# A change to a kernel

A Trainium2 kernel in raw Bass. Each change is traced through the code before it is run; then its result is given, and at the end why.

## The inputs

From the reference program:

~~~python
kernel_name = 'mk_adaln_d1_jaxref_r8_5775f3'
_drawn_inputs = setup_inputs
def setup_inputs(seed: int=0):
    np.random.seed(seed)
    _w = jnp.asarray
    def _L0_attn_setup():
        import jax, jax.numpy as jnp
        import numpy as np
        DT = 1.0
        N_HEAD = 16
        key = jax.random.key(seed)
        ks = jax.random.split(key, 10)
        B, T, D = (2, 256, 128)
        s = 1.0 / np.sqrt(D)
        return {'x': jax.random.normal(ks[0], (B, T, D), dtype=jnp.float32), 'Wq': jax.random.uniform(ks[1], (D, D), jnp.float32, -s, s), 'bq': jnp.zeros((D,), jnp.float32), 'Wk': jax.random.uniform(ks[2], (D, D), jnp.float32, -s, s), 'bk': jnp.zeros((D,), jnp.float32), 'Wv': jax.random.uniform(ks[3], (D, D), jnp.float32, -s, s), 'bv': jnp.zeros((D,), jnp.float32), 'Wo': jax.random.uniform(ks[4], (D, D), jnp.float32, -s, s), 'bo': jnp.zeros((D,), jnp.float32), 'alpha': jnp.float32(0.01)}
    _L0_attn_in = _L0_attn_setup()
    def _L0_ffn_setup():
        import jax, jax.numpy as jnp
        import numpy as np
        B, S, D = (2, 256, 128)
        E, K, F = (16, 2, 64)
        FS = 128
        key = jax.random.key(seed)
        ks = jax.random.split(key, 8)
        def w(k, shape, fan_in):
            return jax.random.normal(k, shape, jnp.float32) / np.sqrt(fan_in).astype(np.float32)
        return {'x': jax.random.normal(ks[0], (B, S, D), jnp.float32), 'Wr': w(ks[1], (D, E), D), 'Wg': w(ks[2], (E, D, F), D), 'Wu': w(ks[3], (E, D, F), D), 'Wd': w(ks[4], (E, F, D), F), 'Sg': w(ks[5], (D, FS), D), 'Su': w(ks[6], (D, FS), D), 'Sd': w(ks[7], (FS, D), FS)}
    _L0_ffn_in = _L0_ffn_setup()
    _L0_c = _w((lambda *s: np.random.randn(*s).astype(np.float32) * 0.05)(8, 128))
    _L0_wmod = _w((lambda *s: np.random.randn(*s).astype(np.float32) * 0.05)(128, 6 * 128) * 128 ** (-0.5))
    _d = {'L0_attn_x': _L0_attn_in['x'], 'L0_attn_Wq': _L0_attn_in['Wq'], 'L0_attn_bq': _L0_attn_in['bq'], 'L0_attn_Wk': _L0_attn_in['Wk'], 'L0_attn_bk': _L0_attn_in['bk'], 'L0_attn_Wv': _L0_attn_in['Wv'], 'L0_attn_bv': _L0_attn_in['bv'], 'L0_attn_Wo': _L0_attn_in['Wo'], 'L0_attn_bo': _L0_attn_in['bo'], 'L0_attn_alpha': _L0_attn_in['alpha'], 'L0_ffn_Wr': _L0_ffn_in['Wr'], 'L0_ffn_Wg': _L0_ffn_in['Wg'], 'L0_ffn_Wu': _L0_ffn_in['Wu'], 'L0_ffn_Wd': _L0_ffn_in['Wd'], 'L0_ffn_Sg': _L0_ffn_in['Sg'], 'L0_ffn_Su': _L0_ffn_in['Su'], 'L0_ffn_Sd': _L0_ffn_in['Sd'], 'L0_c': _L0_c, 'L0_wmod': _L0_wmod}
    _x0 = _d['L0_attn_x']
    _d['L0_attn_x'] = jax.random.normal(jax.random.fold_in(jax.random.key(seed), 1), (8, 256, 128), dtype=_x0.dtype)
    del _x0
    return _d
def setup_inputs(seed=0):
    import zlib
    import numpy as np
    out = dict(_drawn_inputs(seed))
    spreads = {'L0_attn_bq': (0.0, 0.8),
     'L0_attn_bk': (0.0, 0.8),
     'L0_attn_bv': (0.0, 0.564),
     'L0_attn_bo': (0.0, 0.313)}
    factors = {'L0_attn_Wq': 8.0,
     'L0_attn_Wk': 8.0,
     'L0_attn_Wv': 8.0,
     'L0_attn_Wo': 3.802,
     'L0_ffn_Wr': 3.323,
     'L0_ffn_Wg': 3.324,
     'L0_ffn_Wu': 3.144,
     'L0_ffn_Wd': 3.139}
    for name, (base, spread) in spreads.items():
        noise = np.random.default_rng([zlib.crc32(name.encode()), seed]).standard_normal(out[name].shape)
        drawn = base * np.exp(spread * noise) if base else spread * noise
        out[name] = jnp.asarray(drawn.astype(out[name].dtype))
    for name, factor in factors.items():
        out[name] = (out[name] * factor).astype(out[name].dtype)
    return out
~~~

## The kernel

This version passes the check below. Parts that the changes do not touch are left out, as marked.

~~~python
from contextlib import ExitStack
import numpy as np
import concourse.bass as bass
from concourse import mybir
F32 = mybir.dt.float32
F32R = mybir.dt.float32r
BF16 = mybir.dt.bfloat16
ALU = mybir.AluOpType
ACT = mybir.ActivationFunctionType
AX_X = mybir.AxisListType.X
P = 128
NB, SEQ, D = 8, 256, 128
HEADS, HD = 16, 8
E, FE, FS = 16, 64, 128
EPS = 1e-5
CHUNK = 512
NCHUNK = NB * SEQ // CHUNK
TT = CHUNK // P
BPC = CHUNK // SEQ
QUAD = 4
NG = HEADS // QUAD
STEPS = BPC * HEADS
QUADS = STEPS // QUAD
SLOTS = 4
VW, VD = 32, 9
NU = E * FE // P + FS // P
ROUTED = NU - 1
STACK = SLOTS * 16
PAIR = QUAD // 2
# ... lines 30 to 42 stand in the diff
GA_IN, SB_IN, CB_IN, GB_IN = range(2, 6)
def build(nc, x, x_t, c_t, w_first, v_first, w_attn, vecs, alpha, w_r, w_gu, w_d, w_mod, lag, ident, out):
    x_v = x.rearrange("(n p) d -> p n d", p=P)
    cw_dram = nc.dram_tensor("cw_dram", [NCHUNK, E, CHUNK], F32)
    with ExitStack() as ctx:
        def sb(name, shape, dt=F32):
            return ctx.enter_context(nc.sbuf_tensor(name, shape, dt))
        def sem(name):
            return ctx.enter_context(nc.semaphore(name))
        id_f = sb("id_f", [P, P])
        decay = sb("decay", [P, BPC, SEQ])
# ... lines 54 to 64 left out
        wmod_sb = sb("wmod_sb", [P, 6, D])
        ct_sb, silu_c = sb("ct_sb", [P, NB]), sb("silu_c", [P, NB])
        mod_t = sb("mod_t", [P, 6, NB])
        gate_s, gate_m = sb("gate_s", [P, 2, NB]), sb("gate_m", [P, 2, NB])
        bo2, ga_bo = sb("bo2", [P, 1]), sb("ga_bo", [P, NB])
# ... lines 70 to 75 left out
        xt = wgu_sb[:].rearrange("p u h d -> p (u h d)")[:, 0:NB * SEQ]
# ... lines 77 to 83 left out
        qk_st = sb("qk_st", [P, 2, NG, CHUNK], F32R)
        v_one = sb("v_one", [P, 2, TT * HEADS * VW + 16])
        sc = sb("sc", [P, RING, BPC, SEQ])
        mx = sb("mx", [P, RING, BPC])
        pr = sb("pr", [P, RING, BPC, SEQ])
# ... lines 89 to 91 left out
        rsum = sb("rsum", [P, TT * QUAD, 2])
        attn = sb("attn", [P, TT * QUAD, NG, HD])
        attn_t = sb("attn_t", [P, CHUNK])
        lg = sb("lg", [P, TT, E + 8])
        top8 = sb("top8", [P, TT, 8])
        struck = sb("struck", [P, TT, E + 8])
        ex, rz, zs = sb("ex", [P, TT, E]), sb("rz", [P, TT]), sb("zs", [P, TT])
        cw = sb("cw", [P, TT, E])
        cw_t = sb("cw_t", [E, CHUNK])
        cwb = sb("cwb", [P, ROUTED, CHUNK])
        act_hi = sb("act_hi", [P, FR, CHUNK], F32R)
# ... lines 103 to 112 stand in the diff
            "at_done at_ok wo_done rt_ok rx_done x2_ok stats2_ok mv2_ok vare2_ok rstd2_ok nmean2_ok nmr2_ok xn2_ok ln2t_done "
            "h2t_ok h2hi_ok h2lo_ok r_done lg_ok top_ok fill_ok ls_ok struck_ok ex_ok zs_ok rz_ok em_ok "
            "cw_ok cwt_done cwt_ok cw_out "
            "gate_done up_done silu_done mul_done act_ok ahi_ok alo_ok down_done "
            "y_added alo_last").split()}
        s_st = [sem(f"stacked{g}") for g in range(NG)]
        s_cwb = [sem(f"cwb_in{u}") for u in range(ROUTED)]
        s_xt = [sem(f"ld_xt{c}") for c in range(NCHUNK)]
        s_out = sem("out_written")
        block = ctx.enter_context(nc.Block())
# ... lines 123 to 130 left out
        def turn_bank(i, n):
            if i * STEPS + n < NCHUNK * STEPS - PAIR:
                return ps_t[n % PAIR]
# ... lines 134 to 139 left out
        def _(sp):
            def load(ap, dram, done):
                sp.dma_start(ap, dram).then_inc(s[done], 16)
            load(x_all[:, 0:BPC, :], x_v[:, 0:BPC, :], "ld_x0")
            load(ct_sb[:], c_t, "ld_ct")
            load(wmod_sb[:, SA:CA1 + 1, :], w_mod[:, SA:CA1 + 1, :], "ld_mod")
            load(id_f[:], ident, "ld_id")
            load(x_all[:, BPC:TT, :], x_v[:, BPC:TT, :], "ld_x0b")
            load(wf_sb[:], w_first, "ld_first")
            load(decay[:], lag, "ld_decay")
            load(wmod_sb[:, GA_IN:, :], w_mod[:, GA_IN:, :], "ld_mod_b")
            load(wa_sb[:], w_attn, "ld_attn")
            load(x_all[:, TT:, :], x_v[:, TT:, :], "ld_x")
# ... lines 153 to 169 left out
                if c:
                    sp.wait_ge(s["mul_done"], (c - 1) * ROUTED + u + 1)
                for k in range(2):
                    e = 2 * u + k
                    sp.dma_start(cwb[k * FE:k * FE + FE, u, :],
                                 cw_dram[c, e:e + 1, :].to_broadcast([FE, CHUNK])).then_inc(s_cwb[u], 16)
            def out_of(c):
                cols = slice(c * CHUNK, c * CHUNK + CHUNK)
                sp.dma_start(out[:, cols], xt[:, cols]).then_inc(s_out, 16)
            for c in range(NCHUNK):
# ... lines 180 to 186 stand in the diff
                    sp.wait_ge(s["wlo_ok"], 2 * k + 2)
                    cols = slice(k * CHUNK, k * CHUNK + CHUNK)
                    sp.dma_start(xt[:, cols], x_t[:, cols]).then_inc(s_xt[k], 16)
            weights_out(0)
            sp.wait_ge(s["cw_out"], 16)
            for u in range(ROUTED):
                weights_in(0, u)
            weights_out(1)
            for c in range(NCHUNK):
                for u in range(ROUTED):
# ... lines 197 to 205 left out
            for b in range(BPC):
                cols = slice((NB - BPC + b) * SEQ, (NB - BPC + b + 1) * SEQ)
# ... lines 208 to 211 left out
        def _(pool):
            nc.gpsimd.memset(nhalf[:], -0.5).then_inc(s["pool_init"], 1)
            nc.gpsimd.memset(lg[:], NEG).then_inc(s["lg_init"], 1)
            def rstd_of(c, mv_, var_, rstd_, nmean_, ready, mid, done, neg, shifted):
                pool.wait_ge(s[ready], c + 1)
                nc.gpsimd.tensor_scalar(var_[:], mv_[:, :, 1], 1.0, EPS, ALU.mult, ALU.add).then_inc(s[mid], 1)
                if c:
                    pool.wait_ge(s[shifted], c)
                nc.gpsimd.tensor_scalar(nmean_[:], mv_[:, :, 0], -1.0, None, ALU.mult).then_inc(s[neg], 1)
                pool.wait_ge(s[mid], c + 1)
                nc.gpsimd.tensor_tensor(rstd_[:], var_[:], nhalf[:], ALU.pow).then_inc(s[done], 1)
            def shift_of(c, nmean_, rstd_, nmr_, ready, mid, done):
                pool.wait_ge(s[ready], c + 1)
                pool.wait_ge(s[mid], c + 1)
                nc.gpsimd.tensor_tensor(nmr_[:], nmean_[:], rstd_[:], ALU.mult).then_inc(s[done], 1)
            def ln1(c):
                rstd_of(c, mv, var_e, rstd, nmean, "mv_ok", "vare_ok", "rstd_ok", "nmean_ok", "nmr_ok")
                shift_of(c, nmean, rstd, nmr, "rstd_ok", "nmean_ok", "nmr_ok")
# ... lines 230 to 236 left out
            def negdiff(i, q):
                for n in range(QUAD * q, QUAD * q + QUAD):
                    if i == 0 and n == QUAD + 2:
                        ln1(1)
                    pool.wait_ge(s["ttr_done"], i * STEPS + n + 1)
                    for t in range(BPC):
                        last = nc.gpsimd.tensor_scalar(sc[:, n % RING, t, :], sc[:, n % RING, t, :], -1.0,
                                                       mx[:, n % RING, t:t + 1], ALU.mult, ALU.add)
                    last.then_inc(s["nd_done"], 1)
            def biased(c):
                pool.wait_ge(s_xt[c], 16)
                pool.wait_ge(s["gabo_ok"], 1)
                for b in range(BPC):
                    at = c * BPC + b
                    last = nc.gpsimd.tensor_scalar(seq_of(c, b), seq_of(c, b), 1.0, ga_bo[:, at:at + 1], ALU.mult, ALU.add)
                last.then_inc(s["xb_ok"], 1)
            def chunk(i):
                for q in range(QUADS):
                    negdiff(i, q)
                    if q == 2 and i:
                        biased(i - 1)
                    if q == 0 and 0 < i < NCHUNK - 1:
                        ln1(i + 1)
                    if q == (4 if i == NCHUNK - 1 else 6) and i:
                        ln2(i - 1)
            def root_first(tiles_, ready, mid, done):
                pool.wait_ge(s[ready], 1)
# ... lines 264 to 277 stand in the diff
                for u in range(NU if i < NCHUNK - 1 else NU - 1):
                    pool.wait_ge(s["ahi_ok"], i * NU + u + 1)
                    nc.gpsimd.tensor_tensor(act_lo[:, (i * NU + u) % FR, :], act[:, (i * NU + u) % FR, :],
                                            act_hi[:, (i * NU + u) % FR, :].bitcast(F32), ALU.subtract).then_inc(s["alo_ok"], 1)
                    if i == 0 and u == 0:
                        biased(NCHUNK - 1)
                    if i == 0 and u == 7:
                        ln2_root(NCHUNK - 1)
                        ln2_shift(NCHUNK - 1)
        @block.scalar
        def _(act_e):
# ... lines 289 to 291 left out
            def h1(c):
                act_e.wait_ge(s["lnt_done"], c + 1)
                for b in range(BPC):
                    last = affine(h_t[:, seq_cols(b)], ps_m[:, seq_cols(b)], c * BPC + b,
                                  mod_t[:, CA1, :], mod_t[:, SA, :])
                last.then_inc(s["h_ok"], 1)
            def xn_of(c, rstd_, nmr_, dst, ready, done, tiles=range(TT)):
                act_e.wait_ge(s[ready], c + 1)
# ... lines 300 to 304 left out
            def qk_hi_of(c, i, ps):
                act_e.wait_ge(s["qk_mm"], c * 2 + i + 1)
                if c and i == 0:
                    act_e.wait_ge(s_st[NG - 1], c * STACK)
# ... lines 309 to 311 left out
            def v_take(c, ps):
                act_e.wait_ge(s["v_mm"], c + 1)
                if c > 1:
                    act_e.wait_ge(s["pv_done"], (c - 1) * QUADS)
                cells = v_one[:, c % 2, 0:TT * HEADS * VW].rearrange("p (a w) -> p a w", w=VW)
                nc.scalar.activation(cells[:, :, VD:VD + HD], ps[:].rearrange("p (a d) -> p a d", d=HD),
                                     ACT.Copy).then_inc(s["v_ok"], 1)
            def out_t(c, k):
                act_e.wait_ge(s["pv_done"], c * QUADS + 4 * k + 4)
                if 2 * c + k >= 2:
                    act_e.wait_ge(s["c_done"], 2 * c + k - 1)
                nc.scalar.activation(o_t[:, k, :], ps_o[:], ACT.Copy).then_inc(s["ot_ok"], 1)
            def exps(i, q, half):
                for n in range(QUAD * q + PAIR * half, QUAD * q + PAIR * half + PAIR):
                    act_e.wait_ge(s["t_done"], i * STEPS + n + 1)
                    if n % QUAD == 0 and (i or n >= RING):
                        act_e.wait_ge(s["pv_done"], i * QUADS + n // QUAD - 1)
                    nc.scalar.activation(pr[:, n % RING, :, :].rearrange("p a b -> p (a b)"), turn_bank(i, n)[:],
                                         ACT.Exp, scale=-1.0).then_inc(s["exp_done"], 1)
            def attn_take(c):
                act_e.wait_ge(s["at_done"], c + 1)
                nc.scalar.activation(attn_t[:], ps_m[:], ACT.Copy).then_inc(s["at_ok"], 1)
            def x2_take(c):
                act_e.wait_ge(s["rx_done"], c + 1)
                nc.scalar.activation(xs_of(c), ps_m[:].rearrange("p (t d) -> p t d", t=TT), ACT.Copy).then_inc(s["x2_ok"], 1)
            def h2(c):
                act_e.wait_ge(s["ln2t_done"], c + 1)
                if c:
                    act_e.wait_ge(s["h2lo_ok"], c)
                for b in range(BPC):
                    last = affine(h2_t[:, seq_cols(b)], ps_m[:, seq_cols(b)], c * BPC + b,
                                  mod_t[:, CB1, :], mod_t[:, SB_, :])
                last.then_inc(s["h2t_ok"], 1)
            def h2_upper(c):
                act_e.wait_ge(s["h2t_ok"], c + 1)
                nc.scalar.activation(of_chunk(h2_hi, c), h2_t[:], ACT.Copy).then_inc(s["h2hi_ok"], 1)
            def r_take(c):
                act_e.wait_ge(s["r_done"], c + 1)
                if c:
                    act_e.wait_ge(s["struck_ok"], c)
                nc.scalar.activation(lg[:, :, 0:E], ps_m[:, 0:TT * E].rearrange("p (t e) -> p t e", t=TT),
                                     ACT.Copy).then_inc(s["lg_ok"], 1)
            def router_exp(c):
                act_e.wait_ge(s["ls_ok"], c + 1)
                nc.scalar.activation(ex[:], ex[:], ACT.Exp).then_inc(s["ex_ok"], 1)
            def weights_take(c):
                act_e.wait_ge(s["cwt_done"], c + 1)
                if c:
                    act_e.wait_ge(s["cw_out"], 16 * c)
                nc.scalar.activation(cw_t[:], ps_m[0:E, :], ACT.Copy).then_inc(s["cwt_ok"], 1)
            def split(k):
                if k == 0:
                    act_e.wait_ge(s["ld_ffn"], 48)
                nc.scalar.activation(wgu_hi[:, k, :, :], wgu_sb[:, k, :, :], ACT.Copy)
                nc.scalar.activation(wd_hi[:, k, :], wd_sb[:, k, :], ACT.Copy).then_inc(s["whi_ok"], 1)
# ... lines 367 to 372 left out
            def late(i, q):
# ... lines 374 to 382 left out
                if q == 3 and nxt:
                    qk_hi_of(i + 1, 0, ps_m)
# ... lines 385 to 388 left out
                if q == 5 and nxt:
                    qk_hi_of(i + 1, 1, ps_m)
# ... lines 391 to 394 left out
                if q == 6 and nxt:
                    v_take(i + 1, ps_m)
                if q == (7 if nxt else 5) and i > 1:
                    weights_take(i - 2)
            def chunk(i):
                prev, nxt = i > 0, i < NCHUNK - 1
                for q in range(QUADS):
# ... lines 402 to 404 left out
                    elif prev:
# ... lines 406 to 409 left out
                    elif prev:
# ... lines 411 to 417 left out
                    if q == 1 and nxt:
                        xn_of(i + 1, rstd, nmr, xn, "nmr_ok", "xn_ok")
                    if q == 3 and i > 1:
                        router_exp(i - 2)
                    if (i, q) in SPLITS:
                        split(SPLITS.index((i, q)))
            act_e.dma_start(vf_sb[:], v_first).then_inc(s["ld_vf"], 16)
            act_e.dma_start(alpha_sb[:], alpha.to_broadcast([P, 1])).then_inc(s["ld_decay"], 16)
            act_e.dma_start(vec_sb[:], vecs).then_inc(s["ld_attn"], 16)
            act_e.wait_ge(s["ld_ct"], 16)
# ... lines 428 to 435 stand in the diff
                       mod_t[:, SA, :]).then_inc(s[done], 1)
            def first_hi(b):
                for k in range(2):
                    act_e.wait_ge(s["first_mm"], 2 * b + k + 1)
                    nc.scalar.activation(act_hi[:, k, seq_cols(b)], ps_first[2 * b + k][:, 0:SEQ], ACT.Identity,
                                         bias=vf_sb[:, k, 2:3], scale=vf_sb[:, k, 1:2]).then_inc(s["first_hi"], 1)
            act_e.wait_ge(s["modt_ok"], 2)
            h_first(0, "lnt_a", "h_a")
            act_e.wait_ge(s["ld_decay"], 32)
            act_e.wait_ge(s["nalpha_ok"], 1)
            nc.scalar.activation(decay[:], decay[:], ACT.Exp, scale=nalpha[:, 0:1]).then_inc(s["decay_raw"], 1)
            act_e.wait_ge(s["ld_vf"], 16)
# ... lines 448 to 450 left out
            qk_hi_of(0, 0, ps_t[0])
            qk_hi_of(0, 1, ps_t[1])
            act_e.wait_ge(s["vone_ok"], 2)
            v_take(0, ps_m)
# ... lines 455 to 460 left out
            def upper(i, u):
                act_e.wait_ge(s["act_ok"], i * NU + u + 1)
                if i * NU + u >= FR:
                    act_e.wait_ge(s["down_done"], i * NU + u + 1 - FR)
                nc.scalar.activation(act_hi[:, (i * NU + u) % FR, :], act[:, (i * NU + u) % FR, :], ACT.Copy).then_inc(s["ahi_ok"], 1)
            c = NCHUNK - 1
            for i in range(NCHUNK):
                for u in range(NU):
                    act_e.wait_ge(s["gate_done"], i * NU + u + 1)
                    n = i * NU + u
                    gate = ps_gu[2 * n % GU]
                    if u < ROUTED:
                        nc.scalar.activation(gate[:], gate[:], ACT.Silu).then_inc(s["silu_done"], 1)
                    else:
                        if n > 1:
                            act_e.wait_ge(s["act_ok"], n - 1)
                        nc.scalar.activation(gate_u[:, n % 2, :], gate[:], ACT.Silu).then_inc(s["silu_done"], 1)
                    if u:
                        upper(i, u - 1)
                    elif i:
# ... lines 481 to 506 left out
        def _(dve):
# ... lines 508 to 516 left out
            def qk_lo_of(c, i, ps):
                dve.wait_ge(s["qk_hi_ok"], c * 2 + i + 1)
                bias = vec_sb[:, (B_Q, B_K)[i]:(B_Q, B_K)[i] + 1]
                nc.vector.scalar_tensor_tensor(qk[:, (Q_LO, K_LO)[i], :], ps[:], bias,
                                               qk[:, (Q_HI, K_HI)[i], :].bitcast(F32), ALU.add,
                                               ALU.subtract).then_inc(s["qk_lo_ok"], 1)
            def norm(c, k):
                heads = ps_m[:].rearrange("p (a w) -> p a w", w=VW)[:, :, 0:2 * VD].rearrange(
                    "p a (l w) -> p a l w", l=2)
                dve.wait_ge(s["c_done"], 2 * c + k + 1)
                nc.vector.reciprocal(rsum[:], heads[:, :, :, HD]).then_inc(s["rs_ok"], 1)
# ... lines 528 to 530 left out
                nc.vector.tensor_tensor(attn[:, :, 2 * k:2 * k + 2, :], heads[:, :, :, 0:HD],
                                        rsum[:].unsqueeze(3).to_broadcast([P, TT * QUAD, 2, HD]),
                                        ALU.mult).then_inc(s["norm_ok"], 1)
            def scaled_onto_x(c, b, ps, gate):
                at = c * BPC + b
                return nc.vector.scalar_tensor_tensor(seq_of(c, b), ps[:, seq_cols(b)], mod_t[:, gate, at:at + 1],
                                                      seq_of(c, b), ALU.mult, ALU.add)
            def residual(c):
                dve.wait_ge(s["wo_done"], c + 1)
                dve.wait_ge(s["xb_ok"], c + 1)
                for b in range(BPC):
                    last = scaled_onto_x(c, b, ps_m, GA)
# ... lines 543 to 556 left out
            def r_fill(c):
                dve.wait_ge(s["top_ok"], c + 1)
                nc.vector.memset(top8[:, :, 2:8], NEG).then_inc(s["fill_ok"], 1)
# ... lines 560 to 564 left out
            def r_sum(c):
                dve.wait_ge(s["ex_ok"], c + 1)
                nc.vector.tensor_reduce(zs[:], ex[:], AX_X, ALU.add).then_inc(s["zs_ok"], 1)
# ... lines 568 to 570 left out
            def r_keep(c):
                dve.wait_ge(s["struck_ok"], c + 1)
                nc.vector.scalar_tensor_tensor(cw[:], struck[:, :, 0:E], HUGE, ex[:], ALU.is_ge,
                                               ALU.mult).then_inc(s["em_ok"], 1)
            def r_weight(c):
                dve.wait_ge(s["em_ok"], c + 1)
                dve.wait_ge(s["rz_ok"], c + 1)
                nc.vector.tensor_tensor(cw[:], cw[:], rz[:].unsqueeze(2).to_broadcast([P, TT, E]),
                                        ALU.mult).then_inc(s["cw_ok"], 1)
            def head(i, n):
                dve.wait_ge(s["s_done"], i * STEPS + n + 1)
                if i or n >= RING:
                    dve.wait_ge(s["t_done"], i * STEPS + n - RING + 1)
# ... lines 584 to 590 stand in the diff
            def route_b(c):
                r_shift(c)
                r_fill(c)
                r_strike(c)
            def route_c(c):
                r_sum(c)
                r_inverse(c)
                r_keep(c)
                r_weight(c)
            def split(k):
# ... lines 601 to 605 left out
            def early(i, q):
                if q == 2 and i:
                    norm(i - 1, 1)
                if q == 4 and i < NCHUNK - 1:
                    qk_lo_of(i + 1, 0, ps_m)
                if q == (6 if i == NCHUNK - 1 else 7):
                    norm(i, 0)
            def late(i, q):
                prev, nxt = i > 0, i < NCHUNK - 1
                if q == 0 and nxt:
                    if not prev:
                        dve.wait_ge(s["ld_x"], 16)
                    ln_stats(i + 1, stats, "stats_ok")
                    ln_mean(i + 1, stats, mv, "stats_ok", "mv_ok")
                if q == (4 if nxt else 3) and prev:
                    residual(i - 1)
                if q == 5 and nxt:
                    qk_lo_of(i + 1, 1, ps_m)
# ... lines 624 to 639 left out
            def chunk(i):
                for q in range(3 if i == 0 else 0, QUADS):
                    head(i, QUAD * q)
                    early(i, q)
                    for n in range(QUAD * q + 1, QUAD * q + QUAD):
                        head(i, n)
                    late(i, q)
                    if (i, q - 1) in SPLITS:
                        split(SPLITS.index((i, q - 1)))
            nc.vector.memset(attn_t[:], 0.0).then_inc(s["warm_ok"], 1)
            def stats_first(tiles_, loaded, st_done, done):
                dve.wait_ge(s[loaded], 16)
                for t in tiles_:
                    last = nc.vector.bn_stats(stats[:, t, :], x_all[:, t, :])
                last.then_inc(s[st_done], 1)
                dve.wait_ge(s[st_done], 1)
                for t in tiles_:
                    last = nc.vector.bn_aggr(mv[:, t, :], stats[:, t, :])
                last.then_inc(s[done], 1)
            def xn_first(tiles_, ready, done):
                dve.wait_ge(s[ready], 1)
                for t in tiles_:
                    last = nc.vector.tensor_scalar(xn[:, t, :], x_all[:, t, :], mv[:, t, 0:1], rstd[:, t:t + 1],
                                                   ALU.subtract, ALU.mult)
                last.then_inc(s[done], 1)
            def first_lo(b, k):
                dve.wait_ge(s["first_hi"], 2 * b + k + 1)
                nc.vector.scalar_tensor_tensor(qk_st[:, k, 0, seq_cols(b)], ps_first[2 * b + k][:, 0:SEQ], vf_sb[:, k, 0:1],
# ... lines 668 to 708 stand in the diff
            nc.vector.tensor_scalar(gate_s[:], gate_s[:], -1.0, None, ALU.add).then_inc(s["gate_b"], 1)
            dve.wait_ge(s["gate_b"], 2)
            nc.vector.tensor_tensor(gate_m[:], gate, gate_s[:], ALU.mult).then_inc(s["gate_c"], 1)
            for n in range(2 * QUAD, 3 * QUAD):
                head(0, n)
            dve.wait_ge(s["gate_c"], 1)
            nc.vector.scalar_tensor_tensor(gate, gate_m[:], 0.25, gate_s[:], ALU.max, ALU.mult).then_inc(s["gate_ok"], 1)
            dve.wait_ge(s["bo_ok"], 1)
            dve.wait_ge(s["gate_ok"], 1)
            nc.vector.tensor_scalar(ga_bo[:], mod_t[:, GA, :], bo2[:, 0:1], None, ALU.mult).then_inc(s["gabo_ok"], 1)
            for i in range(NCHUNK):
                chunk(i)
            def y_add(c):
                dve.wait_ge(s["down_done"], c * NU + NU)
                for b in range(BPC):
                    last = scaled_onto_x(c, b, ps_y[c % 2], GB)
                last.then_inc(s["y_added"], 1)
            c = NCHUNK - 1
            for i in range(NCHUNK):
                for u in range(NU):
                    n, r = i * NU + u, (i * NU + u) % FR
                    gate, up = ps_gu[2 * n % GU], ps_gu[(2 * n + 1) % GU]
                    dve.wait_ge(s["up_done"], n + 1)
                    if u < ROUTED:
                        dve.wait_ge(s_cwb[u], 32 * (i + 1))
                        nc.vector.tensor_tensor(gate_u[:, n % 2, :], up[:], cwb[:, u, :],
                                                ALU.mult).then_inc(s["mul_done"], 1)
# ... lines 736 to 739 left out
                    nc.vector.tensor_tensor(act[:, r, :], gate_u[:, n % 2, :], (gate if u < ROUTED else up)[:],
                                            ALU.mult).then_inc(s["act_ok"], 1)
# ... lines 742 to 768 left out
            for b in range(BPC):
                scaled_onto_x(c, b, ps_y[c % 2], GB).then_inc(s["y_added"], 1)
        @block.tensor
        def _(pe):
            def mm(o, l, r, start=True, stop=True, check=True, transpose=False):
                return nc.tensor.matmul(o, l, r, start=start, stop=stop, skip_group_check=not check,
                                        is_transpose=transpose or None)
            def transpose4(dst, src):
                for t in range(TT):
                    last = mm(dst[:, t * P:t * P + P], src[:, t, :], id_f[:], transpose=True)
# ... lines 779 to 781 left out
            def lnt(c):
                pe.wait_ge(s["xn_ok"], c + 1)
                transpose4(ps_m, xn).then_inc(s["lnt_done"], 1)
            def project(c, i, ps):
                pe.wait_ge(s["h_ok"], c + 1)
                mm(ps[:], wa_sb[:, (W_Q, W_K)[i], :], h_t[:]).then_inc(s["qk_mm"], 1)
            def project_v(c, ps):
                pe.wait_ge(s["h_ok"], c + 1)
                for t in range(TT):
                    last = mm(ps[:, t * P:t * P + P], h_t[:, t * P:t * P + P], wa_sb[:, W_V, :])
                last.then_inc(s["v_mm"], 1)
            def scores(i, q):
                g, b = q // BPC, q % BPC
                if i == 0 and g == 0:
                    pe.wait_ge(s["first_ok"], 2 * b + 2)
                elif b == 0:
                    pe.wait_ge(s_st[g], (i if g == 0 else i + 1) * STACK)
                if i or q:
                    pe.wait_ge(s["ttr_done"], i * STEPS + QUAD * q)
                for t in range(BPC):
                    for j in range(QUAD):
                        rows, q0 = slice(32 * j, 32 * j + 32), b * SEQ + t * P
                        last = mm(ps_s[j][:, t * SEQ:t * SEQ + SEQ], qk_st[rows, 0, g, q0:q0 + P],
                                  qk_st[rows, 1, g, b * SEQ:b * SEQ + SEQ])
                        if t == BPC - 1:
                            last.then_inc(s["s_done"], 1)
            def turn(i, q, half):
                for n in range(QUAD * q + PAIR * half, QUAD * q + PAIR * half + PAIR):
                    pe.wait_ge(s["nd_done"], i * STEPS + n + 1)
                    if (i or n >= 2) and turn_bank(i, n) in ps_t:
                        pe.wait_ge(s["exp_done"], i * STEPS + n - 1)
                    for kt in range(BPC):
                        for qt in range(BPC):
                            at = kt * SEQ + qt * P
                            last = mm(turn_bank(i, n)[:, at:at + P], sc[:, n % RING, qt, kt * P:kt * P + P], id_f[:],
                                      transpose=True)
                    last.then_inc(s["t_done"], 1)
            def values(i, q):
                g, b = q // BPC, q % BPC
# ... lines 821 to 827 stand in the diff
                    for j in range(QUAD):
                        cell = (((b * BPC + kt) * NG + g) * QUAD + j) * VW + VD * (1 - g % 2)
                        last = mm(ps_o[VW * j:VW * j + VW, b * SEQ:b * SEQ + SEQ],
                                  v_one[:, i % 2, cell:cell + VW], pr[:, (QUAD * q + j) % RING, kt, :],
                                  start=q % 4 == 0 and kt == 0, stop=q % 4 == 3 and kt == BPC - 1, check=False)
                last.then_inc(s["pv_done"], 1)
            def by_token(c, k):
                pe.wait_ge(s["ot_ok"], 2 * c + k + 1)
                transpose4(ps_m, o_t[:, k, :].rearrange("p (t k) -> p t k", t=TT)).then_inc(s["c_done"], 1)
            def attn_turn(c):
                pe.wait_ge(s["norm_ok"], 2 * c + 2)
                transpose4(ps_m, attn[:].rearrange("p (t j) g d -> p t (j g d)", t=TT)).then_inc(s["at_done"], 1)
            def project_o(c):
                pe.wait_ge(s["at_ok"], c + 1)
                mm(ps_m[:], wa_sb[:, W_O, :], attn_t[:]).then_inc(s["wo_done"], 1)
            def res_turn(c):
                pe.wait_ge(s["rt_ok"], c + 1)
                transpose4(ps_m, xt[:, c * CHUNK:c * CHUNK + CHUNK].rearrange("p (t k) -> p t k", t=TT)).then_inc(s["rx_done"], 1)
            def ln2t(c):
                pe.wait_ge(s["xn2_ok"], c + 1)
                transpose4(ps_m, xn2).then_inc(s["ln2t_done"], 1)
            def router(c):
                pe.wait_ge(s["h2t_ok"], c + 1)
                for t in range(TT):
                    last = mm(ps_m[:, t * E:t * E + E], h2_t[:, t * P:t * P + P], wr_sb[:])
                last.then_inc(s["r_done"], 1)
            def weights_turn(c):
                pe.wait_ge(s["cw_ok"], c + 1)
                for t in range(TT):
                    last = mm(ps_m[0:E, t * P:t * P + P], cw[:, t, :], id_f[:], transpose=True)
                last.then_inc(s["cwt_done"], 1)
            def early(i, q):
# ... lines 860 to 879 left out
                if q == 7 and nxt:
                    pe.wait_ge(s["v_ok"], i + 2)
                    by_token(i, 0)
            def middle(i, q):
                if q == 5 and i < NCHUNK - 1:
# ... lines 885 to 888 left out
                    project(i + 1, 1, ps_m)
                if q == 4 and i == NCHUNK - 1:
                    res_turn(i - 1)
            def late(i, q):
# ... lines 893 to 907 left out
                if q == 3 and nxt:
                    if i:
                        pe.wait_ge(s["at_ok"], i)
                    project(i + 1, 0, ps_m)
# ... lines 912 to 925 left out
                if q == 6 and nxt:
                    if i:
                        pe.wait_ge(s["x2_ok"], i)
                    else:
                        pe.wait_ge(s["qk_lo_ok"], 4)
                    project_v(i + 1, ps_m)
                if q == 7 and i > 1 and nxt:
                    pe.wait_ge(s["norm_ok"], 2 * i + 1)
                    weights_turn(i - 2)
            def chunk(i):
                for q in range(QUADS):
                    if i or q:
                        scores(i, q)
# ... lines 939 to 944 stand in the diff
                        turn(i - 1, QUADS - 1, 0)
                    middle(i, q)
                    if q > 1:
                        values(i, q - 2)
                    elif i:
                        values(i - 1, QUADS - 2 + q)
                    late(i, q)
                    if q:
                        turn(i, q - 1, 1)
# ... lines 954 to 965 stand in the diff
                last = mm(ps_s[0][:, k * NB:k * NB + NB], wmod_sb[:, m, :], silu_c[:])
            last.then_inc(s["modt_mm"], 1)
            def lnt_first(b, ready, done):
                pe.wait_ge(s[ready], 1)
                for t in range(BPC * b, BPC * b + BPC):
                    last = mm(ps_first[2 + b][:, t % BPC * P:t % BPC * P + P], xn[:, t, :], id_f[:], transpose=True)
# ... lines 972 to 993 stand in the diff
            project(0, 0, ps_t[0])
# ... lines 995 to 1001 stand in the diff
            values(NCHUNK - 1, QUADS - 2)
            turn(NCHUNK - 1, QUADS - 1, 1)
            pe.wait_ge(s["wlo_ok"], NU)
            def part(i, u, half, done):
                dst, hi, lo = ps_gu[(2 * (i * NU + u) + half) % GU], of_chunk(h2_hi, i), of_chunk(h2_lo, i)
                mm(dst[:], wgu_hi[:, u, half, :], hi, stop=False)
                mm(dst[:], wgu_lo[:, u, half, :], hi, start=False, stop=False)
                mm(dst[:], wgu_hi[:, u, half, :], lo, start=False).then_inc(s[done], 1)
            def down(i, u):
                end = i * NU + u == NCHUNK * NU - 1
# ... lines 1012 to 1014 left out
                hi, lo = act_hi[:, (i * NU + u) % FR, :], act_lo[:, (i * NU + u) % FR, :]
                mm(ps_y[i % 2][:], wd_hi[:, u, :], hi, start=u == 0, stop=False, check=False)
                mm(ps_y[i % 2][:], wd_lo[:, u, :], hi, start=False, stop=False, check=False)
                if end:
                    pe.wait_ge(s["alo_last"], 1)
                mm(ps_y[i % 2][:], wd_hi[:, u, :], lo, start=False, stop=u == NU - 1, check=False).then_inc(s["down_done"], 1)
            c = NCHUNK - 1
            for i in range(NCHUNK):
                if i:
# ... lines 1024 to 1036 stand in the diff
                    if i == 0:
                        if u == 1:
                            pe.wait_ge(s["lg_ok"], c)
                            by_token(c, 1)
                        if u == 3:
                            attn_turn(c)
                        if u == 4:
                            project_o(c)
                        if u == 5:
                            res_turn(c)
# ... lines 1047 to 1060 left out
_OUT = ("out_0_dram", (D, NB * SEQ))
def kernel(**inputs):
# ... lines 1063 to 1071 left out
    def by_slot(w):
        return w.reshape(NG, QUAD, HD, *w.shape[1:]).swapaxes(0, 1).reshape(w.shape)
    rows = np.arange(P)
    feature, slot = rows // 32 * HD + rows % 32 // SLOTS, rows % SLOTS
# ... lines 1076 to 1085 left out
    arrays = {
        "x": a["x"].reshape(NB * SEQ, D), "x_t": a["x"].reshape(NB * SEQ, D).T, "c_t": a["c"].T, "w_first": w_first, "v_first": v_first,
# ... lines 1088 to 1098 left out
    return np.ascontiguousarray(r.results[0][_OUT[0]].T).reshape(NB, SEQ, D)
~~~

## The check

Each version is built for the chip and then run in the instruction-level simulator with its race detector on. The run must end, and the outputs must be finite and agree with the reference within bounds. A version can fail by a data race, a semaphore race, a deadlock, NaN or inf, wrong values, a read of memory that it has not written, or a refusal by the build. The simulator fills memory that was never written with NaN and refuses most reads of bytes that still belong to an earlier tile.

## Change 1, to the kernel above

~~~diff
--- before.py
+++ after.py
@@ -30,13 +30,13 @@
 RING = 2 * QUAD
 SB = QUAD
 FR = 5
-GU = 4
+GU = 5
 LAG_D = 5
 NEG = -3.0e38
 HUGE = 3.0e38
 Q_HI, Q_LO, K_LO, K_HI = range(4)
 SLOT_BLOCKS = ((Q_HI, K_HI), (Q_HI, K_LO), (Q_LO, K_HI), (Q_LO, K_LO))
-SPLITS = ((0, 4), (0, 5), (0, 6), (1, 0), (1, 2), (1, 4), (2, 0), (2, 2), (2, 6))
+SPLITS = ((0, 5), (0, 6), (0, 7), (1, 0), (1, 2), (1, 4), (2, 0), (2, 2), (2, 6))
 W_Q, W_K, W_V, W_O = range(4)
 B_Q, B_K, B_V, B_O = range(4)
 SA, CA1, SB_, CB1, GA, GB = range(6)
@@ -103,10 +103,10 @@
         act_lo = sb("act_lo", [P, FR, CHUNK], F32R)
         bank = [ctx.enter_context(nc.psum_tensor(f"bank{i}", [P, CHUNK], F32)) for i in range(8)]
         ps_s, ps_t, ps_o, ps_m = bank[0:SB], bank[SB:SB + 2], bank[6], bank[7]
-        ps_first = (*ps_t, ps_m, ps_o)
-        ps_gu, ps_y = bank[0:GU], bank[GU:GU + 2]
+        ps_first, ps_mod = (*ps_t, ps_m, ps_o), ps_o[:, P:2 * P]
+        ps_gu, ps_y = (*bank[0:SB], bank[6]), bank[SB:SB + 2]
         s = {n: sem(n) for n in (
-            "ld_x0 ld_x0b ld_ct ld_id ld_vf ld_x xb_ok ld_mod ld_mod_b ld_first ld_attn ld_decay ld_ffn nalpha_ok decay_raw decay_ok silu_ok modt_mm modt_ok modb_mm modb_ok "
+            "ld_x0 ld_x0b ld_ct ld_id ld_vf ld_x xb_ok ld_mod ld_mod_b ld_first ld_attn ld_decay ld_ffn nalpha_ok decay_raw silu_ok modt_mm modt_ok modb_mm modb_ok "
             "stats_a mv_a vare_a rstd_a xn_a lnt_a h_a warm_ok first_mm first_hi first_ok bo_mm bo_ok gate_a gate_b gate_c gate_ok gabo_ok vone_ok pool_init lg_init whi_ok wlo_ok "
             "stats_ok mv_ok vare_ok rstd_ok nmean_ok nmr_ok xn_ok lnt_done h_ok qk_mm qk_hi_ok qk_lo_ok v_mm v_ok "
             "s_done ttr_done nd_done t_done exp_done pv_done ot_ok c_done rs_ok norm_ok "
@@ -180,7 +180,7 @@
                 for g in range(NG):
                     if c or g:
                         stack(c, g)
-                    if c == 0 and g == 1:
+                    if c == 0 and g == NG - 1:
                         for ap, dram in ((wr_sb[:], w_r), (wgu_sb[:], w_gu), (wd_sb[:], w_d)):
                             load(ap, dram, "ld_ffn")
                 for k in {1: (0,), 2: (1,), NCHUNK - 1: (2, 3)}.get(c, ()):
@@ -264,14 +264,18 @@
                 nc.gpsimd.tensor_scalar(var_e[:, tiles_], mv[:, tiles_, 1], 1.0, EPS, ALU.mult, ALU.add).then_inc(s[mid], 1)
                 pool.wait_ge(s[mid], 1)
                 nc.gpsimd.tensor_tensor(rstd[:, tiles_], var_e[:, tiles_], nhalf[:, tiles_], ALU.pow).then_inc(s[done], 1)
-            nc.gpsimd.memset(v_one[:, 0, :], 0.0).then_inc(s["pool_init"], 1)
-            pool.wait_ge(s["pool_init"], 2)
-            cells = v_one[:, 0, 0:TT * HEADS * VW].rearrange("p (a w) -> p a w", w=VW)
-            nc.gpsimd.memset(cells[:, :, VD + HD:VD + HD + 1], 1.0).then_inc(s["vone_ok"], 1)
+            def clear_values(k):
+                nc.gpsimd.memset(v_one[:, k, :], 0.0).then_inc(s["pool_init"], 1)
+                pool.wait_ge(s["pool_init"], 2 + k)
+                cells = v_one[:, k, 0:TT * HEADS * VW].rearrange("p (a w) -> p a w", w=VW)
+                nc.gpsimd.memset(cells[:, :, VD + HD:VD + HD + 1], 1.0).then_inc(s["vone_ok"], 1)
+            clear_values(0)
             root_first(slice(0, BPC), "mv_a", "vare_a", "rstd_a")
             root_first(slice(BPC, TT), "mv_ok", "vare_ok", "rstd_ok")
             nc.gpsimd.tensor_scalar(nmean[:], mv[:, :, 0], -1.0, None, ALU.mult).then_inc(s["nmean_ok"], 1)
             shift_of(0, nmean, rstd, nmr, "rstd_ok", "nmean_ok", "nmr_ok")
+            pool.wait_ge(s["xn_ok"], 1)
+            clear_values(1)
             for i in range(NCHUNK):
                 chunk(i)
             for i in range(NCHUNK):
@@ -428,8 +432,6 @@
             nc.scalar.activation(silu_c[:], ct_sb[:], ACT.Silu).then_inc(s["silu_ok"], 1)
             act_e.wait_ge(s["pool_init"], 1)
             nc.scalar.activation(spare[:], nhalf[:], ACT.Exp)
-            act_e.wait_ge(s["vone_ok"], 1)
-            nc.scalar.activation(v_one[:, 1, :], v_one[:, 0, :], ACT.Copy).then_inc(s["vone_ok"], 1)
             def h_first(b, ready, done):
                 act_e.wait_ge(s[ready], 1)
                 affine(h_t[:, seq_cols(b)], ps_first[2 + b][:, 0:SEQ], b, mod_t[:, CA1, :],
@@ -584,7 +586,7 @@
                 for t in range(BPC):
                     last = nc.vector.tensor_tensor_reduce(
                         sc[:, n % RING, t, :], ps_s[n % SB][:, t * SEQ:t * SEQ + SEQ], decay[:, t, :],
-                        1.0, NEG, ALU.mult, ALU.max, mx[:, n % RING, t:t + 1])
+                        float(HD) ** -0.5, NEG, ALU.mult, ALU.max, mx[:, n % RING, t:t + 1])
                 last.then_inc(s["ttr_done"], 1)
             def route_a(c):
                 r_top(c)
@@ -668,41 +670,37 @@
                                                act_hi[:, k, seq_cols(b)].bitcast(F32), ALU.add,
                                                ALU.subtract).then_inc(s["first_ok"], 1)
             stats_first(range(0, BPC), "ld_x0", "stats_a", "mv_a")
-            stats_first(range(BPC, TT), "ld_x0b", "stats_ok", "mv_ok")
             xn_first(range(0, BPC), "rstd_a", "xn_a")
             dve.wait_ge(s["modt_mm"], 1)
             nc.vector.tensor_copy(mod_t[:, SA, :], ps_s[0][:, 0:NB]).then_inc(s["modt_ok"], 1)
             nc.vector.tensor_scalar(mod_t[:, CA1, :], ps_s[0][:, NB:2 * NB], 1.0, None, ALU.add).then_inc(s["modt_ok"], 1)
-            xn_first(range(BPC, TT), "rstd_ok", "xn_ok")
             dve.wait_ge(s["ld_decay"], 32)
             nc.vector.tensor_scalar(nalpha[:], alpha_sb[:], -1.0, None, ALU.mult).then_inc(s["nalpha_ok"], 1)
+            stats_first(range(BPC, TT), "ld_x0b", "stats_ok", "mv_ok")
             first_lo(0, 0)
             first_lo(0, 1)
+            xn_first(range(BPC, TT), "rstd_ok", "xn_ok")
+            dve.wait_ge(s["lg_init"], 1)
             dve.wait_ge(s["decay_raw"], 1)
-            nc.vector.tensor_scalar(decay[:], decay[:], float(HD) ** -0.5, None, ALU.mult).then_inc(s["decay_ok"], 1)
-            dve.wait_ge(s["modb_mm"], 1)
-            nc.vector.tensor_copy(mod_t[:, SB_, :], ps_m[:, 0:NB]).then_inc(s["modb_ok"], 1)
-            nc.vector.tensor_scalar(mod_t[:, CB1, :], ps_m[:, NB:2 * NB], 1.0, None, ALU.add).then_inc(s["modb_ok"], 1)
-            gate = mod_t[:, GA:GB + 1, :]
-            nc.vector.tensor_copy(gate, ps_m[:, 2 * NB:4 * NB].rearrange("p (m b) -> p m b", m=2)).then_inc(s["gate_a"], 1)
-            dve.wait_ge(s["lg_init"], 1)
-            dve.wait_ge(s["decay_ok"], 1)
             head(0, 0)
             head(0, 1)
+            head(0, 2)
             first_lo(1, 0)
             first_lo(1, 1)
-            head(0, 2)
+            head(0, 3)
             qk_lo_of(0, 0, ps_t[0])
-            head(0, 3)
             qk_lo_of(0, 1, ps_t[1])
             dve.wait_ge(s["bo_mm"], 1)
             nc.vector.tensor_tensor(bo2[:], ps_o[:, 0:1], vec_sb[:, B_O:B_O + 1], ALU.add).then_inc(s["bo_ok"], 1)
-            head(0, 4)
-            head(0, 5)
+            dve.wait_ge(s["modb_mm"], 1)
+            nc.vector.tensor_copy(mod_t[:, SB_, :], ps_mod[:, 0:NB]).then_inc(s["modb_ok"], 1)
+            nc.vector.tensor_scalar(mod_t[:, CB1, :], ps_mod[:, NB:2 * NB], 1.0, None, ALU.add).then_inc(s["modb_ok"], 1)
+            gate = mod_t[:, GA:GB + 1, :]
+            nc.vector.tensor_copy(gate, ps_mod[:, 2 * NB:4 * NB].rearrange("p (m b) -> p m b", m=2)).then_inc(s["gate_a"], 1)
+            for n in range(QUAD, 2 * QUAD):
+                head(0, n)
             dve.wait_ge(s["nmr_ok"], 1)
             late(0, 0)
-            head(0, 6)
-            head(0, 7)
             dve.wait_ge(s["gate_a"], 1)
             nc.vector.tensor_scalar(gate_s[:], gate, 0.0, 2.0, ALU.is_ge, ALU.mult).then_inc(s["gate_b"], 1)
             dve.wait_ge(s["gate_b"], 1)
@@ -821,7 +819,7 @@
                 pe.wait_ge(s["exp_done"], i * STEPS + QUAD * q + QUAD)
                 if q == 0:
                     pe.wait_ge(s["v_ok"], i + 1)
-                    pe.wait_ge(s["bo_ok"], 1)
+                    pe.wait_ge(s["gate_a"], 1)
                 if q % 4 == 0 and (i or q):
                     pe.wait_ge(s["ot_ok"], 2 * i + q // 4)
                 for kt in range(BPC):
@@ -939,6 +937,8 @@
                     early(i, q)
                     if q:
                         if i == 0 and q == 1:
+                            modulate_rest()
+                            project_v(0, ps_m)
                             pe.wait_ge(s["qk_lo_ok"], 2)
                         turn(i, q - 1, 0)
                     elif i:
@@ -954,12 +954,19 @@
                     elif i:
                         turn(i - 1, QUADS - 1, 1)
                     if i == 0 and q == 1:
-                        pe.wait_ge(s["bo_ok"], 1)
+                        pe.wait_ge(s["v_ok"], 1)
                         for k in range(2):
-                            mm(ps_o[:], attn_t[:, 0:P], attn_t[:])
+                            mm(ps_m[:, 0:P], attn_t[:, 0:P], attn_t[:, 0:P])
+            def modulate_rest():
+                pe.wait_ge(s["ld_mod_b"], 16)
+                for k, m in enumerate((SB_IN, CB_IN, GA_IN, GB_IN)):
+                    last = mm(ps_mod[:, k * NB:k * NB + NB], wmod_sb[:, m, :], silu_c[:])
+                last.then_inc(s["modb_mm"], 1)
+            def warm(n):
+                for k in range(n):
+                    mm(ps_o[:, 0:P], attn_t[:, 0:P], attn_t[:, 0:P])
             pe.wait_ge(s["warm_ok"], 1)
-            for k in range(8):
-                mm(ps_o[:, 0:P], attn_t[:, 0:P], attn_t[:, 0:P])
+            warm(8)
             pe.wait_ge(s["ld_mod"], 16)
             pe.wait_ge(s["silu_ok"], 1)
             for k, m in enumerate((SA, CA1)):
@@ -972,22 +979,19 @@
                 last.then_inc(s[done], 1)
             def first(b, k):
                 mm(ps_first[2 * b + k][:, 0:SEQ], wf_sb[:, k, :], h_t[:, seq_cols(b)]).then_inc(s["first_mm"], 1)
-            mm(ps_o[:, 0:P], attn_t[:, 0:P], attn_t[:, 0:P])
+            warm(2)
             pe.wait_ge(s["ld_id"], 16)
             lnt_first(0, "xn_a", "lnt_a")
+            warm(3)
             pe.wait_ge(s["ld_first"], 16)
             pe.wait_ge(s["h_a"], 1)
             first(0, 0)
             first(0, 1)
+            pe.wait_ge(s["modt_ok"], 2)
+            warm(4)
+            scores(0, 0)
             lnt_first(1, "xn_ok", "lnt_done")
-            pe.wait_ge(s["ld_mod_b"], 16)
-            for k, m in enumerate((SB_IN, CB_IN, GA_IN, GB_IN)):
-                last = mm(ps_m[:, k * NB:k * NB + NB], wmod_sb[:, m, :], silu_c[:])
-            last.then_inc(s["modb_mm"], 1)
-            pe.wait_ge(s["modt_ok"], 2)
-            scores(0, 0)
             pe.wait_ge(s["h_ok"], 1)
-            pe.wait_ge(s["gate_a"], 1)
             first(1, 0)
             first(1, 1)
             pe.wait_ge(s["ld_attn"], 32)
@@ -995,7 +999,6 @@
             project(0, 1, ps_t[1])
             pe.wait_ge(s["first_ok"], 4)
             mm(ps_o[:, 0:1], wa_sb[:, W_O, :], vec_sb[:, B_V:B_V + 1]).then_inc(s["bo_mm"], 1)
-            project_v(0, ps_m)
             for i in range(NCHUNK):
                 chunk(i)
             turn(NCHUNK - 1, QUADS - 1, 0)
@@ -1024,13 +1027,17 @@
                     pe.wait_ge(s["h2lo_ok"], i + 1)
                 for u in range(NU):
                     n = i * NU + u
-                    if n > 1:
-                        pe.wait_ge(s["act_ok"], n - 1)
                     if u >= LAG_D:
                         down(i, u - LAG_D)
                     elif i:
                         down(i - 1, u - LAG_D + NU)
+                    if n == 2:
+                        pe.wait_ge(s["ot_ok"], 2 * NCHUNK)
+                    elif n > 2:
+                        pe.wait_ge(s["act_ok"], n - 2)
                     part(i, u, 0, "gate_done")
+                    if n > 1:
+                        pe.wait_ge(s["act_ok"], n - 1)
                     part(i, u, 1, "up_done")
                     if n == 0:
                         values(c, QUADS - 1)
~~~

### Trace

1. Diff in order.
   - GU goes from 4 to 5.
   - SPLITS starts (0,5), (0,6), (0,7) instead of (0,4), (0,5), (0,6).
   - `ps_mod` is `ps_o[:, P:2*P]`; `ps_gu` is banks 0-3 plus 6; `ps_y` stays banks 4 and 5; `decay_ok` goes.
   - The FFN weight loads move to g == NG - 1.
   - GpSimd clears both halves of `v_one`; ScalarE's copy of half 0 into half 1 goes.
   - `head` takes the factor HD**-0.5.
   - The DVE prologue is reordered, and the modulation remainder is read from `ps_mod`.
   - `values` waits on `gate_a` instead of `bo_ok`.
   - TensorE gets `modulate_rest` and `project_v` in chunk 0 at q = 1, warm matmuls in `ps_m`, and a reordered prologue.
   - The FFN loop splits its `act_ok` wait around the two parts.

2. Five rotating banks. With gate at 2n%5 and up at (2n+1)%5: n=0 uses 0,1; n=1 uses 2,3; n=2 uses 4,0; n=3 uses 1,2; n=4 uses 3,4; n=5 uses 0,1. Gate n reuses the index of up n-3 (2n-5 = 2(n-3)+1). `pe.wait_ge(s["act_ok"], n - 2)` covers products through n-3. Up n reuses gate n-2, covered by `act_ok >= n - 1`. At n=35, gate takes index 0, last held by up 32; `act_ok >= 33` covers it. Rotation holds.

3. Index 4 is bank 6, which attention used as `ps_o`. At n=2, `pe.wait_ge(s["ot_ok"], 2 * NCHUNK)` asks for 8, and `out_t` increments once per (c, k), 4*2 = 8. Could that block? `by_token(c, 1)` at u == 1 already waits for 2*3+1+1 = 8, so the new wait adds no dependency.

4. `down` now precedes the `act_ok` wait. It needs results of unit n-5. Its first waits stand in left-out lines 1012 to 1014; nothing is claimed about them.

5. SPLITS has two readers. QUADS = STEPS/QUAD = 32/4 = 8, so q runs 0 to 7. NU = 16*64/128 + 128/128 = 9, one SPLITS entry per unit.
   - ScalarE: `if (i, q) in SPLITS: split(SPLITS.index((i, q)))`. At (0,5), (0,6), (0,7) it does units 0, 1, 2. All nine happen.
   - DVE: `if (i, q - 1) in SPLITS: split(SPLITS.index((i, q - 1)))`. In chunk 0, `for q in range(3 if i == 0 else 0, QUADS)` gives q = 3..7, so q-1 = 2..6. (0,5) hits at q=6 and (0,6) at q=7. (0,7) needs q=8, which does not exist.

6. Does chunk 1 catch it? At i=1, q=0 the key is (1,-1), not (0,7). Keys (1,0), (1,2), (1,4) hit at q=1,3,5; (2,0), (2,2), (2,6) at q=1,3,7. The old table's largest q was 6, so all nine were reached; now DVE makes eight calls and misses unit 2. Printed DVE code has no other `split` call.

7. What counts that? The body of DVE's `split` is left out (lines 601 to 605). Its count can be read from its consumers: `sp.wait_ge(s["wlo_ok"], 2 * k + 2)` guards overwriting 512 columns of `wgu_sb`, that is units 2k and 2k+1 of 256 columns each, so one increment per split. TensorE has `pe.wait_ge(s["wlo_ok"], NU)`, i.e. 9, before the FFN. Eight increments arrive. SP's own waits of 2, 4, 6, 8 are met, but TensorE stops at 8 of 9. Then `gate_done` stays 0, and ScalarE and DVE wait for ever.

8. GpSimd clears. `pool_init` is 1 after `nhalf`, 2 after half 0, 3 after half 1; waits are 2 and 3. `vone_ok` reaches 2, and `act_e.wait_ge(s["vone_ok"], 2)` precedes `v_take(0, ps_m)`. `clear_values(1)` waits on `xn_ok`, which DVE raises after `first_lo(0, 1)`; that needs `first_hi` for b=0, before the `vone_ok` wait. No cycle there.

9. Decay. Dropping the scaling leaves `head` reading after `dve.wait_ge(s["decay_raw"], 1)`. The factor moves into the reduce, whose product gets multiplied by HD**-0.5 instead. The scores keep their value.

10. Chunk 0 at q=1 on TensorE: `scores(0, 1)` waits `ttr_done >= 4`, then `modulate_rest()` waits only `ld_mod_b` and writes bank 6, columns 128 to 159. DVE, after `head(0, 3)`, runs two `qk_lo_of`, then reads `ps_o[:, 0:1]` for `bo2`. Is that read ordered before the matmuls? `ttr_done` = 4 precedes it, and no printed wait on `bo_ok` remains ahead of `modulate_rest`. Columns differ, but the Trainium skill's PSUM page says a TensorE write and a VectorE read in one bank and quadrant collide even at disjoint columns. Left-out `early` and `late` lines might hold a wait. This is a possible bank conflict, depending on timing: DVE still has two 512-wide operations while TensorE has a quad of scores.

11. Neighbours in that prologue. `project_v(0, ps_m)` follows `first_ok >= 4`, so `first(1, 0)`'s bank 7 has been read. The warm matmuls in `ps_m` wait `v_ok >= 1`, so `v_take` is done. `values(0, 0)` waits `gate_a`, behind the last `ps_mod` read. DVE's wait on `modb_mm` needs only DVE work issued before it, heads 0-3 and the `first_lo` calls among it. These close.

12. Weighing: step 7 is a count that cannot be met on any schedule. Step 10 is earlier in time but depends on overlap and on unseen lines. The certain fault ranks first: the run is expected to stop with TensorE waiting for a ninth `wlo_ok`; a bank conflict on bank 6 is the alternative.

Verdict before the run: it deadlocks (chance of passing: 3 in 100).

### Result

The version failed with a data race.

~~~text
PsumBankConflict: PSUM bank conflict (core 0): DVE READ(bank6) and the earlier PE WRITE(bank6) both use PSUM bank 6, partitions 0-31, and nothing orders them: the earlier instruction is PE instruction #50 and engine DVE is only synchronized with PE instructions through #38.
Prior Instruction I-2629 :  PE Matmult out=[dt.float32@bank6_set+152:[[512, 128], [1, 8]]] in=[dt.float32@silu_c_set:[[8, 128], [1, 8]], dt.float32@wmod_sb_set+640:[[768, 128], [1, 128]]] start_tensor_calc=True stop_tensor_calc=True tile_size=(128, 128) tile_position=(0, 0)  update:S[modb_mm]++1
Current Instruction I-1547 : DVE TensorTensor wait:S[bo_mm]>=1 out=[dt.float32@bo2_set:[[1, 128], [1, 1]]] in=[dt.float32@bank6_set:[[512, 128], [1, 1]], dt.float32@vec_sb_set+3:[[4, 128], [1, 1]]] op=AluOpType.add  update:S[bo_ok]++1
~~~

## Trying a fix

Step 10 found it: PE #50, the fourth modulation matmul (`modb_mm`, offset 152 = 128 + 3·8), against the DVE `bo2` read of bank 6, with DVE synchronized only through #38. `modulate_rest` must wait for `bo_ok`. Step 7's skipped unit 2 also needs a reachable `SPLITS` slot.

~~~diff
--- before.py
+++ after.py
@@ -37,5 +37,5 @@
 Q_HI, Q_LO, K_LO, K_HI = range(4)
 SLOT_BLOCKS = ((Q_HI, K_HI), (Q_HI, K_LO), (Q_LO, K_HI), (Q_LO, K_LO))
-SPLITS = ((0, 5), (0, 6), (0, 7), (1, 0), (1, 2), (1, 4), (2, 0), (2, 2), (2, 6))
+SPLITS = ((0, 5), (0, 6), (1, 0), (1, 1), (1, 2), (1, 4), (2, 0), (2, 2), (2, 6))
 W_Q, W_K, W_V, W_O = range(4)
 B_Q, B_K, B_V, B_O = range(4)
@@ -960,4 +960,5 @@
             def modulate_rest():
                 pe.wait_ge(s["ld_mod_b"], 16)
+                pe.wait_ge(s["bo_ok"], 1)
                 for k, m in enumerate((SB_IN, CB_IN, GA_IN, GB_IN)):
                     last = mm(ps_mod[:, k * NB:k * NB + NB], wmod_sb[:, m, :], silu_c[:])
~~~

`bo_ok` follows heads 0 to 3 and both `qk_lo_of` calls, all fed by matmuls already issued, so the wait closes no cycle and orders the `bo2` read before every `ps_mod` write. The nine split keys now reach both engines in unit order, and the first stays at (0, 5). Units 2 and 3 finish in chunk 1, before the `xt` load that counts 4 must serve chunk 2. Left-out waits in the FFN and in the split bodies remain the main risk. Chance of passing: 77 in 100.

The patched version passed the check.

The patched version passed in the simulator and was not run on a chip. The `bo_ok` wait cures the conflict. It also holds `project_v(0, ps_m)` behind both `qk_lo_of` calls and the `bo2` add, an overlap that calling `project_v` before `modulate_rest()` would keep. The new `SPLITS` keys keep the first split at (0, 5) but move unit 2 into chunk 1. No run tested that hunk alone, so the deadlock is not proven.

## Why change 1 failed

The deciding rule is on the Trainium skill's PSUM page: a TensorE write and a VectorE read in one bank and quadrant collide even at disjoint columns. If they overlap in time, a chip raises `PSUM_COLLISION` and the read can return wrong data.

In the kernel before the change, the modulation went to `ps_m`, and the later writes to `ps_o`, the two warm matmuls at q = 1 and `values`, waited for `bo_ok`.

The trace in hindsight. Step 12 went wrong. Step 10 had the exact pair and the missing wait, but step 12 set it below the deadlock because it "depends on overlap and on unseen lines". That assumed the race detector needs the two accesses to coincide. It objects when nothing orders them. The conflict also arises in chunk 0, long before TensorE reaches `pe.wait_ge(s["wlo_ok"], NU)`, so it is met first.

Steps 5 to 7 stand on the printed lines: the DVE loop misses `(0, 7)`, leaving eight printed calls for a wait of 9. One increment per `split` is inferred, its body being left out, left-out DVE lines could hold another call, and the hang was not run. In the patched version all nine entries are reached, so it lacks that fault.

To carry over. When a change moves a matmul's output into a PSUM bank that another engine still reads, check that a semaphore orders the two accesses wherever they share a 32-partition quadrant, even at disjoint columns, and rank an unordered pair in an early chunk ahead of a hang that comes later.
